# Last tile's base half: residual placed in PSUM ahead of the matmuls, and its evacuation split between ScalarE and VectorE

A Trainium2 kernel in raw Bass, reviewed for correctness before it was run.

## The reference

~~~python
import numpy as np
import jax
import jax.numpy as jnp
def _softmax(x, axis=-1):
    return jax.nn.softmax(x, axis=axis)
def _gelu(x):
    return jax.nn.gelu(x, approximate=True)
def _silu(x):
    return jax.nn.silu(x)
def _sigmoid(x):
    return jax.nn.sigmoid(x)
def _layernorm(x, axis=-1, eps=1e-05):
    m = jnp.mean(x, axis=axis, keepdims=True)
    v = jnp.var(x, axis=axis, keepdims=True)
    return (x - m) / jnp.sqrt(v + eps)
def _scatter_add(tgt, idx, src, axis=0):
    return tgt.at[idx].add(src)
def _segment_sum(src, seg, n):
    return jax.ops.segment_sum(src, seg, n)
kernel_name = 'mk_cond_resid_d1_seqx_r8_9592f3'
def setup_inputs(seed: int=0):
    np.random.seed(seed)
    _w = jnp.asarray
    def _rec_inputs():
        import jax
        import jax.numpy as jnp
        _rk = jax.random.key(seed)
        x = -0.000125 + 0.9999 * jax.random.normal(jax.random.fold_in(_rk, 1), (64, 32, 512), jnp.float32)
        _lenS = 32 - jax.random.randint(jax.random.fold_in(_rk, 7), (64,), 0, max(1, 32 // 4) + 1, jnp.int32)
        _lenS2 = 32 - jax.random.randint(jax.random.fold_in(_rk, 8), (64,), 0, max(1, 32 // 4) + 1, jnp.int32)
        itok_B_0_7 = jax.random.randint(jax.random.fold_in(_rk, 11), (64,), 0, 8, jnp.int32)
        return (x, itok_B_0_7)
    x, itok_B_0_7 = _rec_inputs()
    def _L0_cond_setup():
        import jax, jax.numpy as jnp
        import numpy as np
        TOP_K = 2
        LANG_BIAS = 5.0
        SCALING = 32.0 / 16.0
        LANGUAGE_PAD_ID = -1
        key = jax.random.key(seed)
        ks = jax.random.split(key, 6)
        B, T, D, O, E, R = (4, 256, 512, 512, 8, 16)
        x = jax.random.normal(ks[0], (B, T, D), dtype=jnp.float32)
        language_ids = jax.random.randint(ks[1], (B,), 0, E).astype(jnp.int64)
        W = jax.random.normal(ks[2], (O, D), dtype=jnp.float32) * (1.0 / np.sqrt(D))
        Wr = jax.random.normal(ks[3], (E, D), dtype=jnp.float32) * (1.0 / np.sqrt(D))
        A = jax.random.normal(ks[4], (E, R, D), dtype=jnp.float32) * (1.0 / np.sqrt(D))
        Bm = jax.random.normal(ks[5], (O, R), dtype=jnp.float32) * 0.0
        Bm = jnp.broadcast_to(Bm, (E, O, R)) + jax.random.normal(ks[5], (E, O, R), dtype=jnp.float32) * 0.02
        return {'x': x, 'language_ids': language_ids, 'W': W, 'Wr': Wr, 'A': A, 'B': Bm}
    _L0_cond_all = _L0_cond_setup()
    _L0_cond_in = {k: v for k, v in _L0_cond_all.items() if k in ('W', 'Wr', 'A', 'B')}
    del _L0_cond_all
    return {'x': x, 'itok_B_0_7': itok_B_0_7, 'L0_cond_W': _L0_cond_in['W'], 'L0_cond_Wr': _L0_cond_in['Wr'], 'L0_cond_A': _L0_cond_in['A'], 'L0_cond_B': _L0_cond_in['B']}
def reference(x, itok_B_0_7, L0_cond_W, L0_cond_Wr, L0_cond_A, L0_cond_B):
    import jax
    import jax.numpy as jnp
    def _L0_cond_ref(x, language_ids, W, Wr, A, B):
        import jax, jax.numpy as jnp
        import numpy as np
        TOP_K = 2
        LANG_BIAS = 5.0
        SCALING = 32.0 / 16.0
        LANGUAGE_PAD_ID = -1
        base = jnp.einsum('btd,od->bto', x, W)
        E = Wr.shape[0]
        logits = jnp.einsum('btd,ed->bte', x.astype(jnp.float32), Wr.astype(jnp.float32))
        expert_targets = language_ids
        valid = expert_targets >= 0
        tgt = jnp.where(valid, expert_targets, 0)
        bias = jax.nn.one_hot(tgt, E, dtype=logits.dtype) * LANG_BIAS
        bias = jnp.where(valid[:, None], bias, 0.0)
        logits = logits + bias[:, None, :]
        topw, topi = jax.lax.top_k(logits, TOP_K)
        weights = jax.nn.softmax(topw, axis=-1)
        gates = jnp.sum(jax.nn.one_hot(topi, E, dtype=weights.dtype) * weights[..., None], axis=-2)
        gates = gates.astype(x.dtype)
        h = jnp.einsum('btd,erd->bter', x, A)
        lora_out = jnp.einsum('bter,bte,eor->bto', h, gates, B)
        return base + SCALING * lora_out
    x = x + _L0_cond_ref(x, itok_B_0_7, L0_cond_W, L0_cond_Wr, L0_cond_A, L0_cond_B)
    return x
_drawn_inputs = setup_inputs
def setup_inputs(seed=0):
    import zlib
    import numpy as np
    out = dict(_drawn_inputs(seed))
    spreads = {}
    factors = {'L0_cond_Wr': 5.002}
    for name, (base, spread) in spreads.items():
        noise = np.random.default_rng([zlib.crc32(name.encode()), seed]).standard_normal(out[name].shape)
        drawn = base * np.exp(spread * noise) if base else spread * noise
        out[name] = jnp.asarray(drawn.astype(out[name].dtype))
    for name, factor in factors.items():
        out[name] = (out[name] * factor).astype(out[name].dtype)
    return out
~~~

## The kernel before

This version passed the check below.

~~~python
import concourse.bass as bass
from concourse import mybir
from contextlib import ExitStack
FP32 = mybir.dt.float32
FP32R = mybir.dt.float32r
BF16 = mybir.dt.bfloat16
I32 = mybir.dt.int32
U32 = mybir.dt.uint32
ALU = mybir.AluOpType
ACT = mybir.ActivationFunctionType
P = 128
SEQS, SEQ_LEN, D = 64, 32, 512
O = 512
E, R = 8, 16
TOKENS = SEQS * SEQ_LEN
TILES = TOKENS // P
KC = D // P
BANK = 512
ER = E * R
BASE = O // 2
REST = O - BASE
HEADS = REST + ER + E
SLOTS = 3
LANG_BIAS = 5.0
SCALING = 2.0
WARM_UP = 9
WIDTH = HEADS + BASE
FIRST = (0, 1)
FIRST_X = len(FIRST) * P
IDS = 4
GROUPS = 4
GROUPED = GROUPS * SLOTS
def cond_resid_program(nc: bass.Bass, first: bass.AP, xT: bass.AP, x: bass.AP,
                       b: bass.AP, out: bass.AP):
    ctx = ExitStack()
    with ctx:
        def sb(name, shape, dt=FP32):
            return ctx.enter_context(nc.sbuf_tensor(name, shape, dt))
        def ps(name):
            return ctx.enter_context(nc.psum_tensor(name, [P, BANK], FP32))
        def sem(name):
            return ctx.enter_context(nc.semaphore(name))
        first_sb = sb("first_sb", [P, KC, FIRST_X + IDS + WIDTH])
        xT_sb = sb("xT_sb", [P, TILES - len(FIRST), KC * P])
        x_sb = sb("x_sb", [P, TILES, D])
        out_sb = sb("out_sb", [P, TILES, O])
        w_hi = sb("w_hi", [P, KC, WIDTH], FP32R)
        w_lo = sb("w_lo", [P, KC, WIDTH], FP32R)
        b_sb = sb("b_sb", [ER, O])
        b_hi = sb("b_hi", [ER, O], FP32R)
        b_lo = sb("b_lo", [ER, O], FP32R)
        expert = sb("expert", [P, E], I32)
        bias = sb("bias", [P, E])
        ident = sb("ident", [P, P])
        x_hi = sb("x_hi", [P, SLOTS, KC * P], FP32R)
        x_lo = sb("x_lo", [P, SLOTS, KC * P], FP32R)
        gh = [sb(f"gh{s}", [P, ER]) for s in range(SLOTS)]
        ghT_hi = [sb(f"ghT_hi{s}", [ER, P], FP32R) for s in range(SLOTS)]
        ghT_lo = [sb(f"ghT_lo{s}", [ER, P], FP32R) for s in range(SLOTS)]
        logits = sb("logits", [P, E])
        top = sb("top", [P, E])
        top_at = sb("top_at", [P, E], U32)
        top_atf = sb("top_atf", [P, 2])
        e2 = sb("e2", [P, 1])
        den = sb("den", [P, 1])
        rden = sb("rden", [P, 1])
        second = sb("second", [P, E])
        gate = sb("gate", [P, E])
        base_ps = [ps(f"base_ps{s}") for s in range(SLOTS)]
        heads_ps = [ps(f"heads_ps{s}") for s in range(SLOTS)]
        ghT_ps = ps("ghT_ps")
        warm_ps = ps("warm_ps")
        x_landed = sem("x_landed")
        xT_third = sem("xT_third")
        xT_group = sem("xT_group")
        x_group = sem("x_group")
        xT_last = sem("xT_last")
        x_last = sem("x_last")
        wh_landed = sem("wh_landed")
        wb_landed = sem("wb_landed")
        chunk_landed = [sem(f"chunk_landed{k}") for k in range(1, KC)]
        b_landed = sem("b_landed")
        out_stored = sem("out_stored")
        ident_zeroed = sem("ident_zeroed")
        ident_made = sem("ident_made")
        expert_made = sem("expert_made")
        bias_made = sem("bias_made")
        wh_hi_made = sem("wh_hi_made")
        w_hi_made = sem("w_hi_made")
        w_lo_made = sem("w_lo_made")
        b_hi_made = sem("b_hi_made")
        b_lo_made = sem("b_lo_made")
        chunk_hi_made = sem("chunk_hi_made")
        chunk_lo_made = sem("chunk_lo_made")
        x_hi_made = sem("x_hi_made")
        x_lo_made = sem("x_lo_made")
        heads_done = sem("heads_done")
        base_done = sem("base_done")
        logits_made = sem("logits_made")
        top_made = sem("top_made")
        top_at_made = sem("top_at_made")
        top_atf_made = sem("top_atf_made")
        e2_made = sem("e2_made")
        den_made = sem("den_made")
        rden_made = sem("rden_made")
        second_made = sem("second_made")
        gate_made = sem("gate_made")
        gh_made = sem("gh_made")
        transposed = sem("transposed")
        ghT_hi_made = sem("ghT_hi_made")
        ghT_lo_made = sem("ghT_lo_made")
        lora_heads_done = sem("lora_heads_done")
        lora_base_done = sem("lora_base_done")
        heads_read = sem("heads_read")
        out_made = sem("out_made")
        heads_cols, base_cols, all_cols = slice(0, HEADS), slice(HEADS, WIDTH), slice(0, WIDTH)
        chunks = [slice(k * P, (k + 1) * P) for k in range(KC)]
        first_x = [first_sb[:, k, 0:FIRST_X].rearrange("p (t c) -> p t c", c=P) for k in range(KC)]
        ids_at = FIRST_X
        ids_sb = first_sb[:, 0, ids_at:ids_at + 1].bitcast(I32)
        w_sb = first_sb[:, :, FIRST_X + IDS:]
        w = first[:, :, FIRST_X + IDS:]
        block = ctx.enter_context(nc.Block())
        @block.sync
        def _(sp):
            def load(dst, src, t, n, landed):
                sp.dma_start(dst[:, bass.ds(t, n), :], src[:, bass.ds(t, n), :]).then_inc(landed, 16)
            def store(t, n):
                sp.dma_start(out[:, bass.ds(t, n), :], out_sb[:, bass.ds(t, n), :]).then_inc(out_stored, 16)
            def load_xT(t, n, landed):
                load(xT_sb, xT, t - len(FIRST), n, landed)
            sp.dma_start(first_sb[:, 0, 0:FIRST_X + IDS], first[:, 0, 0:FIRST_X + IDS]).then_inc(x_landed, 16)
            sp.dma_start(w_sb[:, 0, base_cols], w[:, 0, base_cols]).then_inc(wb_landed, 16)
            for k in range(2, KC):
                sp.dma_start(first_sb[:, k, :], first[:, k, :]).then_inc(chunk_landed[k - 1], 16)
            load_xT(2, 1, xT_third)
            sp.dma_start(b_sb[:, :], b).then_inc(b_landed, 16)
            load_xT(3, SLOTS, xT_group)
            load(x_sb, x, 0, SLOTS, x_group)
            with sp.Fori(0, GROUPS - 2) as g:
                sp.wait_ge(xT_group, 16 * g + 16)
                sp.wait_ge(x_group, 16 * g + 16)
                load_xT(SLOTS * g + 3 + SLOTS, SLOTS, xT_group)
                load(x_sb, x, SLOTS * g + SLOTS, SLOTS, x_group)
            sp.wait_ge(x_group, 16 * (GROUPS - 1))
            load(x_sb, x, GROUPED - SLOTS, SLOTS, x_group)
            load_xT(GROUPED, TILES - GROUPED, xT_last)
            load(x_sb, x, GROUPED, TILES - GROUPED, x_last)
            with sp.Fori(0, GROUPS) as g:
                sp.wait_ge(out_made, SLOTS * g + SLOTS)
                store(SLOTS * g, SLOTS)
            for t in range(GROUPED, TILES - 2):
                sp.wait_ge(out_made, t + 1)
                store(t, 1)
            for t in range(TILES - 2, TILES):
                sp.wait_ge(heads_read, t + 1)
                sp.dma_start(out[:, t, BASE:O], out_sb[:, t, BASE:O]).then_inc(out_stored, 16)
                sp.wait_ge(out_made, t + 1)
                sp.dma_start(out[:, t, 0:BASE], out_sb[:, t, 0:BASE]).then_inc(out_stored, 16)
            sp.wait_ge(out_stored, 16 * (GROUPS + TILES - 2 - GROUPED + 4))
        @block.gpsimd
        def _(pool):
            nc.gpsimd.memset(ident[:, :], 0.0).then_inc(ident_zeroed, 1)
            nc.gpsimd.iota(expert[:, :], pattern=[[1, E]], base=0, channel_multiplier=0).then_inc(expert_made, 1)
            pool.wait_ge(ident_zeroed, 1)
            nc.gpsimd.affine_select(out=ident[:, :], in_=ident[:, :], compare_op=ALU.not_equal, fill=1.0, base=0,
                                    pattern=[[-1, P]], channel_multiplier=1).then_inc(ident_made, 1)
            def x_lower(t, s):
                pool.wait_ge(x_hi_made, t - 1)
                nc.gpsimd.tensor_tensor(x_lo[:, s, :], xT_sb[:, t - len(FIRST), :], x_hi[:, s, :].bitcast(FP32),
                                        ALU.subtract).then_inc(x_lo_made, 1)
            def chunk_lower(k, tiles):
                nc.gpsimd.tensor_tensor(x_lo[:, tiles, chunks[k]], first_x[k][:, tiles, :],
                                        x_hi[:, tiles, chunks[k]].bitcast(FP32), ALU.subtract).then_inc(chunk_lo_made, 1)
            for k in range(KC):
                pool.wait_ge(chunk_hi_made, k + 1)
                if k == 1:
                    chunk_lower(k, slice(0, 1))
                    chunk_lower(k, slice(1, 2))
                else:
                    chunk_lower(k, slice(0, 2))
            pool.wait_ge(b_lo_made, 1)
            x_lower(2, 2)
            with pool.Fori(0, GROUPS) as g:
                for j in range(3, 3 + SLOTS):
                    x_lower(SLOTS * g + j, j % SLOTS)
            for t in range(3 + GROUPED, TILES):
                x_lower(t, t % SLOTS)
        @block.scalar
        def _(act):
            def chunk_upper(k):
                nc.scalar.activation(x_hi[:, 0:2, chunks[k]], first_x[k], ACT.Copy).then_inc(chunk_hi_made, 1)
            def w_upper(k, cols):
                nc.scalar.activation(w_hi[:, k, cols], w_sb[:, k, cols], ACT.Copy).then_inc(w_hi_made, 1)
            def x_upper(t, s, landed, count):
                act.wait_ge(landed, count)
                if not (isinstance(t, int) and t < SLOTS):
                    act.wait_ge(base_done, t - SLOTS + 1)
                nc.scalar.activation(x_hi[:, s, :], xT_sb[:, t - len(FIRST), :], ACT.Copy).then_inc(x_hi_made, 1)
            def ghT_upper(t, s, src=ghT_ps):
                act.wait_ge(transposed, t + 1)
                nc.scalar.activation(ghT_hi[s][:, :], src[:, 0:P], ACT.Copy).then_inc(ghT_hi_made, 1)
            def exponential(t):
                act.wait_ge(top_made, t + 1)
                nc.scalar.activation(e2[:, :], top[:, 0:1], ACT.Exp, scale=-1.0,
                                     bias=top[:, 1:2]).then_inc(e2_made, 1)
            act.dma_start(w_sb[:, 0, heads_cols], w[:, 0, heads_cols]).then_inc(wh_landed, 16)
            act.dma_start(first_sb[:, 1, :], first[:, 1, :]).then_inc(chunk_landed[0], 16)
            act.wait_ge(x_landed, 16)
            chunk_upper(0)
            act.wait_ge(wb_landed, 16)
            w_upper(0, base_cols)
            for k in range(1, KC):
                act.wait_ge(chunk_landed[k - 1], 16)
                chunk_upper(k)
                w_upper(k, base_cols if k == 1 else all_cols)
            x_upper(2, 2, xT_third, 16)
            act.wait_ge(b_landed, 16)
            nc.scalar.activation(b_hi[:, :], b_sb[:, :], ACT.Copy).then_inc(b_hi_made, 1)
            exponential(0)
            def step(t, j, landed, count):
                x_upper(t + 1, (j + 1) % SLOTS, landed, count)
                ghT_upper(t - 1, (j - 1) % SLOTS)
                exponential(t)
            exponential(1)
            ghT_upper(0, 0)
            with act.Fori(0, GROUPS - 1) as g:
                for j in range(2, 2 + SLOTS):
                    step(SLOTS * g + j, j, xT_group, 16 * g + 16)
            for t in range(GROUPED - 1, TILES - 1):
                step(t, t, xT_last, 16)
            exponential(TILES - 1)
            ghT_upper(TILES - 2, (TILES - 2) % SLOTS)
            ghT_upper(TILES - 1, (TILES - 1) % SLOTS, warm_ps)
        @block.vector
        def _(dve):
            def ghT_lower(t, s, src=ghT_ps):
                dve.wait_ge(ghT_hi_made, t + 1)
                nc.vector.tensor_tensor(ghT_lo[s][:, :], src[:, 0:P], ghT_hi[s][:, :].bitcast(FP32),
                                        ALU.subtract).then_inc(ghT_lo_made, 1)
            def best_two(t, s):
                dve.wait_ge(heads_done, t + 1)
                nc.vector.tensor_tensor(logits[:, :], heads_ps[s][:, HEADS - E:HEADS], bias[:, :],
                                        ALU.add).then_inc(logits_made, 1)
                dve.wait_ge(bias_made, 1)
                dve.wait_ge(logits_made, t + 1)
                nc.vector.max(top[:, :], logits[:, :]).then_inc(top_made, 1)
                dve.wait_ge(bias_made, 1)
                dve.wait_ge(top_made, t + 1)
                nc.vector.max_index(top_at[:, :], top[:, :], logits[:, :]).then_inc(top_at_made, 1)
                dve.wait_ge(top_at_made, t + 1)
                nc.vector.tensor_copy(top_atf[:, :], top_at[:, 0:2]).then_inc(top_atf_made, 1)
                dve.wait_ge(e2_made, t + 1)
                nc.vector.tensor_scalar(den[:, :], e2[:, :], 1.0, 1.0 / SCALING, ALU.add, ALU.mult).then_inc(den_made, 1)
            def gates(t):
                dve.wait_ge(top_atf_made, t + 1)
                nc.vector.tensor_scalar(second[:, :], expert[:, :], top_atf[:, 1:2], e2[:, :],
                                        ALU.is_equal, ALU.mult).then_inc(second_made, 1)
                dve.wait_ge(den_made, t + 1)
                nc.vector.reciprocal(rden[:, :], den[:, :]).then_inc(rden_made, 1)
                dve.wait_ge(second_made, t + 1)
                nc.vector.scalar_tensor_tensor(gate[:, :], expert[:, :], top_atf[:, 0:1], second[:, :],
                                               ALU.is_equal, ALU.add).then_inc(gate_made, 1)
            def gated(t, s):
                dve.wait_ge(rden_made, t + 1)
                dve.wait_ge(gate_made, t + 1)
                nc.vector.scalar_tensor_tensor(
                    gh[s][:, :].rearrange("p (e r) -> p e r", r=R),
                    heads_ps[s][:, REST:REST + ER].rearrange("p (e r) -> p e r", r=R), rden[:, :],
                    gate[:, :].rearrange("p (e a) -> p e a", a=1).to_broadcast([P, E, R]),
                    ALU.mult, ALU.mult).then_inc(gh_made, 1)
            def out_rest(t, s, landed, count):
                dve.wait_ge(lora_heads_done, t + 1)
                dve.wait_ge(landed, count)
                nc.vector.tensor_tensor(out_sb[:, t, BASE:O], heads_ps[s][:, 0:REST], x_sb[:, t, BASE:O],
                                        ALU.add).then_inc(heads_read, 1)
            def out_base(t, s):
                dve.wait_ge(lora_base_done, t + 1)
                nc.vector.tensor_tensor(out_sb[:, t, 0:BASE], base_ps[s][:, 0:BASE], x_sb[:, t, 0:BASE],
                                        ALU.add).then_inc(out_made, 1)
            def step(t, j, landed, count):
                s, before = j % SLOTS, (j - 1) % SLOTS
                ghT_lower(t - 1, before)
                best_two(t, s)
                gates(t)
                gated(t, s)
                out_rest(t - 1, before, landed, count)
                out_base(t - 1, before)
            def w_lower(k, cols):
                nc.vector.tensor_tensor(w_lo[:, k, cols], w_sb[:, k, cols], w_hi[:, k, cols].bitcast(FP32),
                                        ALU.subtract).then_inc(w_lo_made, 1)
            def heads_upper(k):
                nc.vector.tensor_copy(w_hi[:, k, heads_cols], w_sb[:, k, heads_cols]).then_inc(wh_hi_made, 1)
            dve.wait_ge(wh_landed, 16)
            heads_upper(0)
            dve.wait_ge(wh_hi_made, 1)
            w_lower(0, heads_cols)
            dve.wait_ge(w_hi_made, 1)
            w_lower(0, base_cols)
            dve.wait_ge(expert_made, 1)
            dve.wait_ge(x_landed, 16)
            nc.vector.tensor_scalar(bias[:, :], expert[:, :], ids_sb, LANG_BIAS, ALU.is_equal,
                                    ALU.mult).then_inc(bias_made, 1)
            dve.wait_ge(chunk_landed[0], 16)
            heads_upper(1)
            dve.wait_ge(wh_hi_made, 2)
            w_lower(1, heads_cols)
            dve.wait_ge(w_hi_made, 2)
            w_lower(1, base_cols)
            for k in range(2, KC):
                dve.wait_ge(w_hi_made, k + 1)
                w_lower(k, heads_cols)
                w_lower(k, base_cols)
            dve.wait_ge(b_hi_made, 1)
            nc.vector.tensor_tensor(b_lo[:, :], b_sb[:, :], b_hi[:, :].bitcast(FP32),
                                    ALU.subtract).then_inc(b_lo_made, 1)
            best_two(0, 0)
            gates(0)
            gated(0, 0)
            best_two(1, 1)
            ghT_lower(0, 0)
            gates(1)
            gated(1, 1)
            out_rest(0, 0, x_group, 16)
            out_base(0, 0)
            step(2, 2, x_group, 16)
            step(3, 3, x_group, 16)
            with dve.Fori(1, GROUPS) as g:
                for j in range(1, 1 + SLOTS):
                    step(SLOTS * g + j, j, x_group, 16 * g + 16)
            for t in range(GROUPED + 1, TILES - 2):
                step(t, t, x_last, 16)
            t0, t1, t2 = range(TILES - 3, TILES)
            s0, s1, s2 = t0 % SLOTS, t1 % SLOTS, t2 % SLOTS
            ghT_lower(t0, s0)
            best_two(t1, s1)
            gates(t1)
            gated(t1, s1)
            out_rest(t0, s0, x_last, 16)
            out_base(t0, s0)
            best_two(t2, s2)
            ghT_lower(t1, s1)
            gates(t2)
            gated(t2, s2)
            out_rest(t1, s1, x_last, 16)
            out_base(t1, s1)
            ghT_lower(t2, s2, warm_ps)
            out_rest(t2, s2, x_last, 16)
            out_base(t2, s2)
        @block.tensor
        def _(pe):
            def product(dst, s, cols, k, n, last_n=2):
                xs = x_lo if n == 2 else x_hi
                ws = w_lo if n == 1 else w_hi
                return nc.tensor.matmul(dst, xs[:, s, chunks[k]], ws[:, k, cols],
                                        start=(k == 0 and n == 0), stop=(k == KC - 1 and n == last_n))
            def heads_product(s, k, n, last_n=2):
                return product(heads_ps[s][:, 0:HEADS], s, heads_cols, k, n, last_n)
            def base_product(s, k, n):
                return product(base_ps[s][:, 0:BASE], s, base_cols, k, n)
            def heads(s, ks):
                for k in ks:
                    for n in range(3):
                        last = heads_product(s, k, n)
                return last
            def base(s, ks):
                for k in ks:
                    for n in range(3):
                        last = base_product(s, k, n)
                return last
            def transpose(t, s, dst=ghT_ps):
                pe.wait_ge(gh_made, t + 1)
                nc.tensor.transpose(dst[:, 0:P], gh[s][:, :], ident[:, :]).then_inc(transposed, 1)
            def lora(t, s, heads_done_only=False):
                halves = ((heads_ps[s][:, 0:REST], slice(BASE, O), lora_heads_done),
                          (base_ps[s][:, 0:BASE], slice(0, BASE), lora_base_done))
                pe.wait_ge(ghT_hi_made, t + 1)
                for bs in (b_hi, b_lo):
                    for dst, cols, _ in halves:
                        nc.tensor.matmul(dst, ghT_hi[s][:, :], bs[:, cols], start=False, stop=False,
                                         skip_group_check=True)
                pe.wait_ge(ghT_lo_made, t + 1)
                for dst, cols, done in halves:
                    last = nc.tensor.matmul(dst, ghT_lo[s][:, :], b_hi[:, cols], start=False, stop=True,
                                            skip_group_check=True)
                    if done is lora_heads_done or not heads_done_only:
                        last.then_inc(done, 1)
            def tile_ready(t):
                pe.wait_ge(x_hi_made, t - 1)
                pe.wait_ge(x_lo_made, t - 1)
                if not (isinstance(t, int) and t < SLOTS):
                    pe.wait_ge(out_made, t - SLOTS + 1)
            def step(t, j):
                s, before = j % SLOTS, (j - 1) % SLOTS
                tile_ready(t)
                heads(s, (0, 1, 2))
                transpose(t - 1, before)
                heads(s, (3,)).then_inc(heads_done, 1)
                base(s, (0, 1, 2))
                lora(t - 1, before)
                base(s, (3,)).then_inc(base_done, 1)
            ones = nc.const_aps.tensor(1.0, [P, P], BF16)
            ones_moving = nc.const_aps.tensor(1.0, [P, BANK], BF16)
            def warm(times):
                for _ in range(times):
                    nc.tensor.matmul(warm_ps[:, :], ones, ones_moving, start=True, stop=True)
            warm(WARM_UP)
            pe.wait_ge(chunk_hi_made, 1)
            pe.wait_ge(wh_hi_made, 1)
            for t in FIRST:
                heads_product(t, 0, 0)
            pe.wait_ge(w_hi_made, 1)
            for t in FIRST:
                base_product(t, 0, 0)
            pe.wait_ge(chunk_lo_made, 1)
            for t in FIRST:
                heads_product(t, 0, 2)
                base_product(t, 0, 2)
            pe.wait_ge(w_lo_made, 1)
            for t in FIRST:
                heads_product(t, 0, 1)
            pe.wait_ge(w_lo_made, 2)
            for t in FIRST:
                base_product(t, 0, 1)
            for k in range(1, KC):
                pe.wait_ge(chunk_hi_made, k + 1)
                if k == 1:
                    pe.wait_ge(wh_hi_made, 2)
                else:
                    pe.wait_ge(w_hi_made, k + 1)
                for t in FIRST:
                    heads_product(t, k, 0)
                if k == 1:
                    pe.wait_ge(w_hi_made, 2)
                for t in FIRST:
                    base_product(t, k, 0)
                if k == 1:
                    for t in FIRST:
                        pe.wait_ge(chunk_lo_made, t + 2)
                        heads_product(t, 1, 2)
                        base_product(t, 1, 2)
                else:
                    pe.wait_ge(chunk_lo_made, k + 2)
                    for t in FIRST:
                        heads_product(t, k, 2, last_n=1)
                    if k < KC - 1:
                        for t in FIRST:
                            base_product(t, k, 2)
                pe.wait_ge(w_lo_made, 2 * k + 1)
                for t in FIRST:
                    last = heads_product(t, k, 1, last_n=1)
                    if k == KC - 1:
                        last.then_inc(heads_done, 1)
                pe.wait_ge(w_lo_made, 2 * k + 2)
                for t in FIRST:
                    base_product(t, k, 1)
                    if k == KC - 1:
                        base_product(t, k, 2).then_inc(base_done, 1)
            pe.wait_ge(x_hi_made, 1)
            for k in range(KC):
                for n in range(2):
                    heads_product(2, k, n)
            pe.wait_ge(x_lo_made, 1)
            heads_product(2, 0, 2)
            pe.wait_ge(ident_made, 1)
            transpose(0, 0)
            for k in range(1, KC):
                last = heads_product(2, k, 2)
            last.then_inc(heads_done, 1)
            base(2, (0, 1))
            pe.wait_ge(b_lo_made, 1)
            lora(0, 0)
            transpose(1, 1)
            base(2, (2, 3)).then_inc(base_done, 1)
            lora(1, 1)
            step(3, 3)
            with pe.Fori(0, GROUPS - 1) as g:
                for j in range(4, 4 + SLOTS):
                    step(SLOTS * g + j, j)
            for t in range(GROUPED + 1, TILES - 2):
                step(t, t)
            t0, t1, t2 = range(TILES - 3, TILES)
            s0, s1, s2 = t0 % SLOTS, t1 % SLOTS, t2 % SLOTS
            tile_ready(t1)
            heads(s1, (0, 1, 2))
            transpose(t0, s0)
            heads(s1, (3,)).then_inc(heads_done, 1)
            tile_ready(t2)
            heads(s2, (0, 1))
            lora(t0, s0)
            heads(s2, (2, 3)).then_inc(heads_done, 1)
            transpose(t1, s1)
            base(s1, range(KC)).then_inc(base_done, 1)
            base(s2, (0,))
            lora(t1, s1)
            transpose(t2, s2, warm_ps)
            base(s2, (1, 2))
            lora(t2, s2, heads_done_only=True)
            base(s2, (3,)).then_inc(lora_base_done, 1)
def kernel(x, itok_B_0_7, L0_cond_W, L0_cond_Wr, L0_cond_A, L0_cond_B):
    import numpy as np
    import concourse.bacc as bacc
    from concourse.bass_utils import run_bass_kernel_spmd
    x, W, Wr, A, B = (np.asarray(a) for a in (x, L0_cond_W, L0_cond_Wr, L0_cond_A, L0_cond_B))
    tokens = x.reshape(P, TILES, KC, P)
    weights = np.concatenate([W[BASE:], A.reshape(ER, D), Wr, W[:BASE]]).reshape(WIDTH, KC, P).transpose(2, 1, 0)
    xT = tokens.transpose(3, 1, 2, 0)
    ahead = len(FIRST)
    first_x = xT[:, :ahead].transpose(0, 2, 1, 3).reshape(P, KC, FIRST_X)
    ids = np.asarray(itok_B_0_7).astype(np.int32).reshape(SEQS).repeat(P // SEQS).view(np.float32)
    ids = np.broadcast_to(ids.reshape(P, 1, 1), (P, KC, IDS))
    arrays = {
        "in_first": np.concatenate([first_x, ids, weights], axis=2),
        "in_xT": np.ascontiguousarray(xT[:, ahead:]).reshape(P, TILES - ahead, KC * P),
        "in_x": np.ascontiguousarray(tokens).reshape(P, TILES, D),
        "in_b": np.ascontiguousarray(B.transpose(0, 2, 1)).reshape(ER, O),
    }
    nc = bacc.Bacc("TRN2", target_bir_lowering=False, num_devices=1)
    args = [nc.dram_tensor(name, a.shape, mybir.dt.from_np(a.dtype), kind="ExternalInput").ap()
            for name, a in arrays.items()]
    args.append(nc.dram_tensor("out", (P, TILES, O), FP32, kind="ExternalOutput").ap())
    cond_resid_program(nc, *args)
    r = run_bass_kernel_spmd(nc, [arrays], core_ids=[0])
    return r.results[0]["out"].reshape(SEQS, SEQ_LEN, O)
~~~

## The change

The kernel's tail waits on the final VectorE add that combines the last tile's base product with `x`. This version has ScalarE copy that slice of `x` into the idle base bank early, and TensorE then accumulates the last tile's base and LoRA products onto it. What remains at the end is a plain copy out of PSUM. VectorE takes the left 128 columns and ScalarE the right 128, so the last store can start sooner.

~~~diff
--- before.py
+++ after.py
@@ -112,8 +112,10 @@
         lora_heads_done = sem("lora_heads_done")
         lora_base_done = sem("lora_base_done")
         heads_read = sem("heads_read")
         out_made = sem("out_made")
+        last_x_placed = sem("last_x_placed")
+        last_right_made = sem("last_right_made")
         heads_cols, base_cols, all_cols = slice(0, HEADS), slice(HEADS, WIDTH), slice(0, WIDTH)
         chunks = [slice(k * P, (k + 1) * P) for k in range(KC)]
         first_x = [first_sb[:, k, 0:FIRST_X].rearrange("p (t c) -> p t c", c=P) for k in range(KC)]
         ids_at = FIRST_X
@@ -155,8 +157,10 @@
             for t in range(TILES - 2, TILES):
                 sp.wait_ge(heads_read, t + 1)
                 sp.dma_start(out[:, t, BASE:O], out_sb[:, t, BASE:O]).then_inc(out_stored, 16)
                 sp.wait_ge(out_made, t + 1)
+                if t == TILES - 1:
+                    sp.wait_ge(last_right_made, 1)
                 sp.dma_start(out[:, t, 0:BASE], out_sb[:, t, 0:BASE]).then_inc(out_stored, 16)
             sp.wait_ge(out_stored, 16 * (GROUPS + TILES - 2 - GROUPED + 4))
         @block.gpsimd
         def _(pool):
@@ -228,11 +232,19 @@
                 for j in range(2, 2 + SLOTS):
                     step(SLOTS * g + j, j, xT_group, 16 * g + 16)
             for t in range(GROUPED - 1, TILES - 1):
                 step(t, t, xT_last, 16)
-            exponential(TILES - 1)
-            ghT_upper(TILES - 2, (TILES - 2) % SLOTS)
-            ghT_upper(TILES - 1, (TILES - 1) % SLOTS, warm_ps)
+            last = TILES - 1
+            act.wait_ge(x_last, 16)
+            act.wait_ge(out_made, last - SLOTS + 1)
+            nc.scalar.activation(base_ps[last % SLOTS][:, 0:BASE], x_sb[:, last, 0:BASE],
+                                 ACT.Copy).then_inc(last_x_placed, 1)
+            exponential(last)
+            ghT_upper(last - 1, (last - 1) % SLOTS)
+            ghT_upper(last, last % SLOTS, warm_ps)
+            act.wait_ge(lora_base_done, last + 1)
+            nc.scalar.activation(out_sb[:, last, BASE // 2:BASE], base_ps[last % SLOTS][:, BASE // 2:BASE],
+                                 ACT.Copy).then_inc(last_right_made, 1)
         @block.vector
         def _(dve):
             def ghT_lower(t, s, src=ghT_ps):
                 dve.wait_ge(ghT_hi_made, t + 1)
@@ -345,9 +357,10 @@
             out_rest(t1, s1, x_last, 16)
             out_base(t1, s1)
             ghT_lower(t2, s2, warm_ps)
             out_rest(t2, s2, x_last, 16)
-            out_base(t2, s2)
+            dve.wait_ge(lora_base_done, t2 + 1)
+            nc.vector.tensor_copy(out_sb[:, t2, 0:BASE // 2], base_ps[s2][:, 0:BASE // 2]).then_inc(out_made, 1)
         @block.tensor
         def _(pe):
             def product(dst, s, cols, k, n, last_n=2):
                 xs = x_lo if n == 2 else x_hi
@@ -366,8 +379,15 @@
             def base(s, ks):
                 for k in ks:
                     for n in range(3):
                         last = base_product(s, k, n)
+                return last
+            def base_onto_x(s, ks):
+                for k in ks:
+                    for n in range(3):
+                        last = nc.tensor.matmul(base_ps[s][:, 0:BASE], (x_lo if n == 2 else x_hi)[:, s, chunks[k]],
+                                                (w_lo if n == 1 else w_hi)[:, k, base_cols], start=False,
+                                                stop=(k == KC - 1 and n == 2), skip_group_check=True)
                 return last
             def transpose(t, s, dst=ghT_ps):
                 pe.wait_ge(gh_made, t + 1)
                 nc.tensor.transpose(dst[:, 0:P], gh[s][:, :], ident[:, :]).then_inc(transposed, 1)
@@ -490,14 +510,15 @@
             lora(t0, s0)
             heads(s2, (2, 3)).then_inc(heads_done, 1)
             transpose(t1, s1)
             base(s1, range(KC)).then_inc(base_done, 1)
-            base(s2, (0,))
+            pe.wait_ge(last_x_placed, 1)
+            base_onto_x(s2, (0,))
             lora(t1, s1)
             transpose(t2, s2, warm_ps)
-            base(s2, (1, 2))
+            base_onto_x(s2, (1, 2))
             lora(t2, s2, heads_done_only=True)
-            base(s2, (3,)).then_inc(lora_base_done, 1)
+            base_onto_x(s2, (3,)).then_inc(lora_base_done, 1)
 def kernel(x, itok_B_0_7, L0_cond_W, L0_cond_Wr, L0_cond_A, L0_cond_B):
     import numpy as np
     import concourse.bacc as bacc
     from concourse.bass_utils import run_bass_kernel_spmd
~~~

## The check

The check is the build for the chip, then a run in the instruction-level simulator with its race detector on. The run must end, and the outputs must be finite and agree with the reference within bounds. The ways it can end:

A. it passes
B. a data race: two accesses to the same memory (SBUF, PSUM or DRAM) that nothing orders, a PSUM bank conflict among them
C. a semaphore race: a wait that different increments can meet, or an increment or clear that is not ordered with a wait and can change what the wait sees
D. deadlock or hang: instructions wait on each other for ever, whether the build finds the cycle, the simulator stops, or the run times out
E. NaN or inf turns up in an output or on the way
F. wrong values: finite, but they differ from the reference by more than the check allows
G. a read of memory that was never written or still holds another tile's data, or an access out of bounds
H. the build refuses the kernel: no space, an operand or instruction that the hardware rules do not allow, or a check of the builder such as low-precision accumulation
I. the chip stops the program with an error

## The review, before the run

The last tile is t = 15, so its slot is 15 % 3 = 0 and the bank in question is `base_ps[0]`. Each PSUM tensor is [128, 512] fp32, exactly one 2 KiB bank. The eight tensors fill the eight banks.

**Evacuation of `base_ps[0]` (highest risk).** VectorE runs `dve.wait_ge(lora_base_done, t2 + 1)` and then copies `base_ps[s2][:, 0:BASE // 2]`. ScalarE runs `act.wait_ge(lora_base_done, last + 1)` and then copies `base_ps[last % SLOTS][:, BASE // 2:BASE]`. Both waits are for 16, and one increment releases them: `base_onto_x(s2, (3,)).then_inc(lora_base_done, 1)`.

No semaphore connects the two copies. `out_made` and `last_right_made` are only joined later, by SP before the store. The columns are disjoint (0–127 and 128–255), but both lie in the first 1 KiB of the same bank and both cover all 128 partitions, so every quadrant is shared.

The Trainium skill's page "PSUM — Partial Sum Buffer" says that two engines in the same bank and quadrant at once collide even on disjoint columns. It explicitly includes a ScalarE read against a VectorE read. The chip does not arbitrate such accesses.

The earlier version never let two engines share a bank unordered. `ghT_lower` waits for `ghT_hi_made` before reading what ScalarE read, and the heads and base halves have separate banks. Its pass therefore does not show that this pattern is tolerated. The open point is whether the detector counts read against read.

**Seed write against older users.** ScalarE waits for `out_made` ≥ 13, which is `out_base(12)`, the last reader of this bank. That read had waited for `lora_base_done` ≥ 13, so PE's tile-12 writes are ordered too. `x_last` ≥ 16 covers `x_sb`. PE waits for `last_x_placed` ≥ 1 before `base_onto_x(s2, (0,))`. Safe.

**Written bits.** Tile 12's `base_product` at k = 0, n = 0 used `start=True` on columns 0:256 of this bank, and its writes left those bits set. No later `start=True` touches the bank. ScalarE writes do not change the bits, so the `start=False` matmuls add onto `x`. The seed is nonzero and safe only because of this history, which holds here. `skip_group_check=True` matches the existing LoRA matmuls.

**Deadlock.** ScalarE reaches the seed after `step(14)`. Its `exponential(14)` needs `best_two(14)`, which VectorE issues after `out_base(12)`, so the wait for 13 is already met. `heads_done` 16 and transposes 13 and 14 precede PE's wait for `last_x_placed`. `ghT_upper(15)` needs the transpose into `warm_ps`, which does not depend on ScalarE's final copy. No cycle.

**Counts.**
- `lora_base_done`: 15 from `lora(0..14)` plus 1 from the final base matmul = 16.
- `out_made`: 15 from `out_base` plus 1 from the copy = 16.
- `last_x_placed` and `last_right_made`: one increment and one wait each.
- `out_stored`: number of stores unchanged.

Each semaphore is incremented by one engine or queue. Safe.

**Output.** The two copies write disjoint columns of `out_sb[:, 15]`. SP waits for both `out_made` ≥ 16 and `last_right_made` ≥ 1 before storing 0:BASE. Columns BASE:O still go through `heads_read`. Safe.

**Operands and numerics.** All operands of the new copies are fp32, and ScalarE's PSUM write is a 4-byte dtype. The k/n order covers all 12 products plus three LoRA terms. Adding `x` first changes only fp32 rounding. Every slice is in bounds and written before it is read.

**Least trust:** the two final copies out of `base_ps[0]`, released together by `lora_base_done` and ordered by nothing.

A 33%, B 58%, C 1%, D 1%, E 1%, F 3%, G 1%, H 1%, I 1%

Forecast: B.

## The result

The version failed with a data race.

~~~text
PsumBankConflict: PSUM bank conflict (core 0): Activation READ(base_ps0) and the earlier DVE READ(base_ps0) both use PSUM bank 0, partitions 0-31, and nothing orders them: the earlier instruction is DVE instruction #204 and engine Activation is only synchronized with DVE instructions through #202. Two engines may not access one 2048-byte PSUM bank within the same 32-partition quadrant at the same time, reads included and whether or not their bytes overlap (here partitions 0-127 on DVE and 0-127 on Activation): the bank is one single-ported RAM per partition and the hardware does not arbitrate. On trn2 the NEFF runs to completion and NRT reports TRAINIUM_NC_ERROR_TYPE_PSUM_COLLISION (NRT_EXEC_COMPLETED_WITH_ERR, code 1004), a colliding read can return corrupted data and a colliding Activation or DVE write is mostly dropped; measured for every pairing of a PE write, an Activation read or write and a DVE read or write in one block, clean across quadrants and across banks. Order the two with a semaphore wait, or put them on different banks. (neuron-cc's scheduler fences such pairs, in a pass concourse does not run; Tile serializes the accesses to each PSUM bank.)
Prior Instruction I-694 : DVE TensorCopy wait:S[lora_base_done]>=16 out=[dt.float32@out_sb_set+7680:[[8192, 128], [1, 128]]] in=[dt.float32@base_ps0_set:[[512, 128], [1, 128]]]  update:S[out_made]++1
Current Instruction I-320 : ACT Activation wait:S[lora_base_done]>=16 out=[dt.float32@out_sb_set+7808:[[8192, 128], [1, 128]]] in=[dt.float32@base_ps0_set+128:[[512, 128], [1, 128]], 0, 1, 0] func=ActivationFunctionType.Copy  update:S[last_right_made]++1
Prior Instruction Traceback:
  File 
~~~

## The repair

A later version passed the same check. Against the failing version:

~~~diff
--- before.py
+++ after.py
@@ -114,7 +114,6 @@
         heads_read = sem("heads_read")
         out_made = sem("out_made")
         last_x_placed = sem("last_x_placed")
-        last_right_made = sem("last_right_made")
         heads_cols, base_cols, all_cols = slice(0, HEADS), slice(HEADS, WIDTH), slice(0, WIDTH)
         chunks = [slice(k * P, (k + 1) * P) for k in range(KC)]
         first_x = [first_sb[:, k, 0:FIRST_X].rearrange("p (t c) -> p t c", c=P) for k in range(KC)]
@@ -158,8 +157,6 @@
                 sp.wait_ge(heads_read, t + 1)
                 sp.dma_start(out[:, t, BASE:O], out_sb[:, t, BASE:O]).then_inc(out_stored, 16)
                 sp.wait_ge(out_made, t + 1)
-                if t == TILES - 1:
-                    sp.wait_ge(last_right_made, 1)
                 sp.dma_start(out[:, t, 0:BASE], out_sb[:, t, 0:BASE]).then_inc(out_stored, 16)
             sp.wait_ge(out_stored, 16 * (GROUPS + TILES - 2 - GROUPED + 4))
         @block.gpsimd
@@ -241,9 +238,6 @@
             exponential(last)
             ghT_upper(last - 1, (last - 1) % SLOTS)
             ghT_upper(last, last % SLOTS, warm_ps)
-            act.wait_ge(lora_base_done, last + 1)
-            nc.scalar.activation(out_sb[:, last, BASE // 2:BASE], base_ps[last % SLOTS][:, BASE // 2:BASE],
-                                 ACT.Copy).then_inc(last_right_made, 1)
         @block.vector
         def _(dve):
             def ghT_lower(t, s, src=ghT_ps):
@@ -359,7 +353,7 @@
             ghT_lower(t2, s2, warm_ps)
             out_rest(t2, s2, x_last, 16)
             dve.wait_ge(lora_base_done, t2 + 1)
-            nc.vector.tensor_copy(out_sb[:, t2, 0:BASE // 2], base_ps[s2][:, 0:BASE // 2]).then_inc(out_made, 1)
+            nc.vector.tensor_copy(out_sb[:, t2, 0:BASE], base_ps[s2][:, 0:BASE]).then_inc(out_made, 1)
         @block.tensor
         def _(pe):
             def product(dst, s, cols, k, n, last_n=2):
~~~

## Which parts matter

Each of these was run through the same check:

- only the part of the repair at lines 161 to 162 (from `if t == TILES - 1:`) of the failing version: failed with a data race, as before
- only the part of the repair at lines 244 to 246 (from `act.wait_ge(lora_base_done, last + 1)`) of the failing version: deadlocked ("DeadlockException: Deadlock detected! / simulate(): machine quiescent with 5 timeline(s) still parked — deadlock: /   core 0 I-1118: parked on SemWait { wait: SyncWait { sync_type: semaphore, id: 97, ant_name: Some("barrier_Pool_Activation_PE_DVE_SP_release"), wait_mode: sem_ge_imm, wait_value: Some(1), wait_reg: None }, receive_overhead_ns: 4 }")
- only the part of the repair at lines 362 to 362 (from `nc.vector.tensor_copy(out_sb[:, t2, 0:BASE // 2], base_ps[s2][:, 0:BAS`) of the failing version: failed with a data race, as before
- the repair without its part at lines 117 to 117 (from `last_right_made = sem("last_right_made")`) of the failing version: passed the check
- the repair without its part at lines 362 to 362 (from `nc.vector.tensor_copy(out_sb[:, t2, 0:BASE // 2], base_ps[s2][:, 0:BAS`) of the failing version: read memory that it had not written, or went out of bounds ("RuntimeError: Attempt to read data for sbuf tensor out_sb (id: 9) accessed memory that's partially uninitialized")

## Why

The fault is a pair of reads that empty the last tile's base bank. VectorE ends with `dve.wait_ge(lora_base_done, t2 + 1)` and copies `base_ps[s2][:, 0:BASE // 2]`. ScalarE ends with `act.wait_ge(lora_base_done, last + 1)` and copies `base_ps[last % SLOTS][:, BASE // 2:BASE]`.

The last tile is 15 and its slot is 0, so both read `base_ps0`. The tool's message calls this PSUM bank 0.

Both waits ask for 16, and the last TensorE matmul raises `lora_base_done` to 16. That orders each read after the matmuls. It says nothing about the two reads between themselves. Their results, `out_made` and `last_right_made`, meet only on SP before the store, which is too late to order the reads.

The columns are disjoint: 0–127 on VectorE, 128–255 on ScalarE. That does not help, because both ranges lie in one 2 KiB bank and both reads cover partitions 0–127. The conflict is per bank and 32-partition quadrant, reads included.

The message says ScalarE is synchronized with VectorE through #202, while the copy is #204. This fits the code if waits are not numbered. Before the copy come `out_rest(t2, s2, x_last, 16)` and `ghT_lower(t2, s2, warm_ps)`. The latter reaches ScalarE through `pe.wait_ge(ghT_lo_made, t + 1)` and then `lora_base_done`. Nothing carries the copy itself to ScalarE.

The deletion of ScalarE's final wait and activation (lines 244 to 246) removes the race. Afterwards VectorE alone reads the bank once the matmuls are done. This is a cure, and its price is the two-engine split.

The runs of parts show what else belongs with it:

- **Lines 244 to 246 alone:** deadlock. On SP, `sp.wait_ge(last_right_made, 1)` stands before the last store, and the deleted activation held the only increment. SP waits for ever. The message shows a timeline parked on the barrier's release, which fits engines that have finished and wait for SP.
- **Lines 161 to 162 alone:** data race as before. Dropping SP's wait leaves both reads in place. The part is needed only as companion to the deletion.
- **Line 362 alone:** data race as before. A wider VectorE copy leaves ScalarE's read unordered.
- **The repair without line 362:** a partially uninitialized read of `out_sb`. No engine writes columns 128–255 of the last tile, yet the store reads 0:BASE. No race is reported there.
- **The repair without line 117:** passes. The unused semaphore `last_right_made` is harmless.

The rest of the change survives in the passing version: ScalarE's placing of `x` in `base_ps`, the wait on `last_x_placed`, and the `start=False` matmuls of `base_onto_x`. They have nothing to do with the failure.

Two ways to keep the split were not run. One is a semaphore between the two copies, which serializes them and so gives up their overlap. The other is to put the two halves in different banks; all eight banks are allocated, and the nonzero seed needs set written bits in whichever bank takes a half. The evidence does not settle whether the split would have saved time.

## On a chip

It would probably do harm on a chip: one increment releases both reads, so they are likely to overlap, and the Trainium skill's "PSUM — Partial Sum Buffer" page reports that ScalarE and VectorE reads in one bank and quadrant at once raise `PSUM_COLLISION` (status 1004) and mostly return wrong data, even on disjoint columns. The tool's message gives the same status and says that a colliding read can return corrupted data; this kernel was not run on a chip.

## The review in hindsight

The review forecast B and named the exact pair of reads. The deciding step was to ask what orders the two copies against each other, apart from what orders each after the matmuls: "No semaphore connects the two copies." It then compared bank and quadrant where column ranges would have looked safe, and noted that read against read counts.

It also asked whether the previous pass excused the pattern, and found that `ghT_lower` waits for `ghT_hi_made` before reading what ScalarE read. That closed the tempting argument that such sharing had already been accepted.

Its 33% on a pass fits the stated open point, "whether the detector counts read against read". The kernel's code could not settle that; the run did, with "reads included".

Its other findings hold up: the nonzero seed, the written bits and the wait for `out_made` of 13 all remain in the version that passed.

## What to carry to other kernels

When work on a PSUM bank is split between two engines, check the order by bank and 32-partition quadrant. Disjoint columns do not separate the accesses, and two reads conflict like any other pair. Two waits on one semaphore value order each waiter after the producer and leave the waiters unordered with each other. When one half of such a split is removed, remove its downstream wait and widen the other half in the same edit: here, removing that half alone deadlocked, and removing it with its wait but without the widening read unwritten SBUF.
